# A change to a kernel

A Trainium2 kernel in raw Bass for eight cores. Each change is traced through the code before it is run; then its result is given, and at the end why.

## The inputs

From the reference program:

~~~python
kernel_name = 'mk_sandwich_d1_jaxref_1024_83c07e'
def setup_inputs(seed: int = 0):
    np.random.seed(seed)
    _w = jnp.asarray
    def _L0_attn_setup():
        import jax, jax.numpy as jnp
        import numpy as np
        D_MODEL = 1024
        NUM_HEADS = 16
        WINDOW = 128
        DISP = WINDOW // 2
        SHIFTED = True
        NEG = -9000000000000000.0
        def _create_mask(w):
            m = np.ones((w, w), dtype=np.float32)
            m[:DISP, -DISP:] = 0.0
            m[-DISP:, :DISP] = 0.0
            return jnp.asarray(m)
        key = jax.random.key(seed)
        ks = jax.random.split(key, 5)
        b, s, d = (4, 8192, D_MODEL)
        sc = 1.0 / np.sqrt(d)
        return {'x': jax.random.normal(ks[0], (b, s, d), jnp.float32), 'w_qkv': jax.random.normal(ks[1], (d, 3 * d), jnp.float32) * sc, 'b_qkv': jax.random.normal(ks[2], (3 * d,), jnp.float32) * 0.02, 'w_o': jax.random.normal(ks[3], (d, d), jnp.float32) * sc, 'b_o': jax.random.normal(ks[4], (d,), jnp.float32) * 0.02}
    _L0_attn_in = _L0_attn_setup()
    def _L0_ffn_setup():
        import jax, jax.numpy as jnp
        import numpy as np
        B, S, D = (2, 2048, 1024)
        I = 512
        E = 16
        TOP_K = 2
        def _mlp(x, wg, wu, wd):
            return jnp.einsum('bsi,id->bsd', jax.nn.silu(x @ wg) * (x @ wu), wd)
        key = jax.random.key(seed)
        ks = jax.random.split(key, 10)
        sc_d = 1.0 / np.sqrt(D)
        sc_i = 1.0 / np.sqrt(I)
        return {'x': jax.random.normal(ks[0], (B, S, D), dtype=jnp.float32), 'gate_w': jax.random.normal(ks[1], (D, E), dtype=jnp.float32) * sc_d, 'gate_b': jnp.zeros((E,), dtype=jnp.float32), 'shared_wg': jax.random.normal(ks[2], (D, I), dtype=jnp.float32) * sc_d, 'shared_wu': jax.random.normal(ks[3], (D, I), dtype=jnp.float32) * sc_d, 'shared_wd': jax.random.normal(ks[4], (I, D), dtype=jnp.float32) * sc_i, 'experts_wg': jax.random.normal(ks[5], (E, D, I), dtype=jnp.float32) * sc_d, 'experts_wu': jax.random.normal(ks[6], (E, D, I), dtype=jnp.float32) * sc_d, 'experts_wd': jax.random.normal(ks[7], (E, I, D), dtype=jnp.float32) * sc_i}
    _L0_ffn_in = _L0_ffn_setup()
    _d = {
        "L0_attn_x": _L0_attn_in["x"],
        "L0_attn_w_qkv": _L0_attn_in["w_qkv"],
        "L0_attn_b_qkv": _L0_attn_in["b_qkv"],
        "L0_attn_w_o": _L0_attn_in["w_o"],
        "L0_attn_b_o": _L0_attn_in["b_o"],
        "L0_ffn_gate_w": _L0_ffn_in["gate_w"],
        "L0_ffn_gate_b": _L0_ffn_in["gate_b"],
        "L0_ffn_shared_wg": _L0_ffn_in["shared_wg"],
        "L0_ffn_shared_wu": _L0_ffn_in["shared_wu"],
        "L0_ffn_shared_wd": _L0_ffn_in["shared_wd"],
        "L0_ffn_experts_wg": _L0_ffn_in["experts_wg"],
        "L0_ffn_experts_wu": _L0_ffn_in["experts_wu"],
        "L0_ffn_experts_wd": _L0_ffn_in["experts_wd"],
    }
    _x0 = _d["L0_attn_x"]
    _d["L0_attn_x"] = jax.random.normal(jax.random.fold_in(jax.random.key(seed), 1), (8, 4096, 1024), dtype=_x0.dtype)
    del _x0
    return _d
~~~

## The kernel

This version passes the check below. Parts that the changes do not touch are left out, as marked.

~~~python
from contextlib import ExitStack
import numpy as np
import concourse.bass as bass
import concourse.mybir as mybir
F32 = mybir.dt.float32
HALF = mybir.dt.float16
I32 = mybir.dt.int32
U8 = mybir.dt.uint8
NPHALF = np.float16
AF = mybir.ActivationFunctionType
ALU = mybir.AluOpType
AX = mybir.AxisListType
D = 1024
NE = 16
DI = 512
NQ = 2
ST = 128 * NQ
NSEG = 2 * NQ
NSLOT = 4
# ... lines 20 to 29 stand in the diff
NOB = 3
def build(ntok):
    nc = bass.Bass("TRN2", target_bir_lowering=False)
    NT = ntok // 128
# ... lines 34 to 39 stand in the diff
    wo = nc.dram_tensor("wo", [D, D], F32, kind="ExternalInput")
    gatew = nc.dram_tensor("gatew", [D, NE], F32, kind="ExternalInput")
    swg = nc.dram_tensor("swg", [D, DI], F32, kind="ExternalInput")
    swu = nc.dram_tensor("swu", [D, DI], F32, kind="ExternalInput")
    swd = nc.dram_tensor("swd", [DI, D], F32, kind="ExternalInput")
    ewg = nc.dram_tensor("ewg", [NE, D, DI], F32, kind="ExternalInput")
    ewu = nc.dram_tensor("ewu", [NE, D, DI], F32, kind="ExternalInput")
    ewd = nc.dram_tensor("ewd", [NE, DI, D], F32, kind="ExternalInput")
    bqk = nc.dram_tensor("bqk", [128, 16], F32, kind="ExternalInput")
# ... lines 49 to 55 stand in the diff
    z2h = nc.dram_tensor("z2h", [ntok, D], HALF)
    yh = nc.dram_tensor("yh", [NTILE * 128, D], F32)
    scr = nc.dram_tensor("scr", [NE + 1, 128, NCH * 512], HALF)
    ctx = ExitStack()
# ... lines 60 to 71 stand in the diff
    oh2 = sb("oh2", [128, NT, NE], HALF)
    gw1 = sb("gw1", [128, NT], F32)
    gw2 = sb("gw2", [128, NT], F32)
# ... lines 75 to 77 left out
    idx = sb("idx", [128, NJ], I32)
    t_slot = sb("t_slot", [128, NJ], I32)
    t_src = sb("t_src", [128, NJ], I32)
    t_flag = sb("t_flag", [128, NJ], I32)
# ... lines 82 to 88 left out
    st4 = sb("st4", [128, 6], F32)
    nm4, rstd4, nmr4 = st4[:, 0:2], st4[:, 2:4], st4[:, 4:6]
    ids = cst[:, 0:128]
# ... lines 92 to 107 stand in the diff
    z1_tm = sb("z1_tm", [128, 2, D], HALF, ctx_a)
    z1_fm = sb("z1_fm", [128, 8, ST], HALF, ctx_a)
    qf = sb("qf", [128, 8, ST], HALF, ctx_a)
    kf = sb("kf", [128, 8, ST], HALF, ctx_a)
    vt = sb("vt", [128, NQ, D], HALF, ctx_a)
    of = sb("of", [128, 8, ST], HALF, ctx_a)
    ctx_f = ExitStack()
    bobf = sb("bobf", [128, D], F32, ctx_f)
    ctx_f.close()
    z2_tm = sb("z2_tm", [128, 2, D], HALF, ctx_a)
    sm = sb("sm", [128, 2, 512], F32, ctx_a)
    psb = sb("psb", [128, 2, 512], HALF, ctx_a)
    pts = sb("pts", [128, 2, 512], HALF, ctx_a)
    bvm = sb("bvm", [128, 8, 128], HALF, ctx_a)
    bobs = sb("bobs", [128, D], HALF, ctx_a)
    esel = sb("esel", [128, 128], HALF, ctx_a)
    gatew_sb = sb("gatew_sb", [128, 8, NE], HALF, ctx_a)
    bqk_sb = sb("bqk_sb", [128, 16], F32, ctx_a)
    bqk8 = sb("bqk8", [128, 8], F32, ctx_a)
    bvc = sb("bvc", [128, 8], F32, ctx_a)
    mx = sb("mx", [128, 2, 8], F32, ctx_a)
    ssum = sb("ssum", [128, 8], F32, ctx_a)
    rr = sb("rr", [128, 8], F32, ctx_a)
    glr = sb("glr", [128, 2, GB * NQ, NE], F32, ctx_a)
    gl = sb("gl", [128, GB * NQ, NE], F32, ctx_a)
    ge = sb("ge", [128, GB * NQ, NE], F32, ctx_a)
    m1 = sb("m1", [128, GB * NQ], F32, ctx_a)
    m2 = sb("m2", [128, GB * NQ], F32, ctx_a)
    mi = sb("mi", [128, GB * NQ], F32, ctx_a)
# ... lines 137 to 153 stand in the diff
    posf = sb("posf", [128, 2, NT], F32, ctx_r)
    til_i = sb("til_i", [128, 2, NT], I32, ctx_r)
    row_i = sb("row_i", [128, 2, NT], I32, ctx_r)
    til_f = sb("til_f", [128, 2, NT], F32, ctx_r)
    row_f = sb("row_f", [128, 2, NT], F32, ctx_r)
    ej = sb("ej", [128, NJ], F32, ctx_r)
# ... lines 160 to 165 stand in the diff
    ob = sb("ob", [128, NOB, D], F32, ctx_y)
    sb("slot_room", [128, NCH * 1024], U8, ctx_y)
    y1b = sb("y1b", [128, NYB, D], F32, ctx_y)
    y2b = sb("y2b", [128, NYB, D], F32, ctx_y)
    ctx_y.close()
    psa = ctx.enter_context(nc.psum_tensor("PSA", [128, 8, 512], F32))
    PS = psa.ap()
    PSH = psa.ap().bitcast(HALF)
# ... lines 174 to 178 left out
    s_conv0 = sem("s_conv0")
    s_conv1 = sem("s_conv1")
    s_x = [sem(f"s_xld{i}") for i in range(NX)]
# ... lines 182 to 187 stand in the diff
    s_cvs = sem("s_cvs")
    s_shw = sem("s_shw")
    s_yst = [sem(f"s_yst{i}") for i in range(3)]
    s_y1 = [sem(f"s_y1_{i}") for i in range(NYB)]
    s_y2 = [sem(f"s_y2_{i}") for i in range(NYB)]
    s_x2l = [sem(f"s_x2l{i}") for i in range(NXB)]
# ... lines 194 to 206 left out
    s_ix = sem("s_ix")
# ... lines 208 to 212 left out
    s_su = sem("s_su")
    s_sd = sem("s_sd")
# ... lines 215 to 228 left out
    s_sgs = sem("s_sgs")
# ... lines 230 to 240 left out
    s_oh = sem("s_oh")
    s_tbl = sem("s_tbl")
    s_idx = sem("s_idx")
# ... lines 244 to 247 left out
    s_sh = sem("s_sh")
# ... lines 249 to 261 left out
    def prog_gpsimd(gp):
# ... lines 263 to 289 left out
        for r in range(2):
            gp.wait_ge(s_z2st[r], 16 * (NT // 2))
        gp.wait_ge(s_idx, 1)
        for j in range(NTILE):
            if j >= 4:
                gp.wait_ge(s_zt, j - 3)
            gp.indirect_dma_start(
                out=zt[:, j % 4, :], out_offset=None, in_=z2h[:, :],
                in_offset=bass.IndirectOffsetOnAxis(ap=idx[:, j:j + 1], axis=0)).then_inc(s_zg[j % 4], 16)
# ... lines 299 to 309 left out
        for t in range(NT):
# ... lines 311 to 314 left out
            gp.wait_ge(s_x2l[t % NXB], 16 * n_of(t, NXB))
            gp.tensor_tensor(out=ob[:, t % NOB, :], in0=ob[:, t % NOB, :], in1=x2b[:, t % NXB, :],
                             op=ALU.add).then_inc(s_fin, 1)
    def prog_sync(sp):
# ... lines 319 to 323 left out
        sp.dma_start(out=cst[:, :], in_=consth[:, :]).then_inc(s_cst, 16)
        sp.dma_start(out=bqk_sb[:, :], in_=bqk[:, :]).then_inc(s_cst, 16)
        load_x(2)
        load_x(3)
        sp.dma_start(out=cf[:, :], in_=constf[:, :]).then_inc(s_bias, 16)
        sp.dma_start(out=gbb[:, :], in_=gbrow.ap().broadcast_to([128, NE])).then_inc(s_bias, 16)
        sp.dma_start(out=bvc[:, :], in_=bvcol[:, :]).then_inc(s_bias, 16)
        sp.dma_start(out=bobf[0:1, :], in_=borow[:, :]).then_inc(s_bias, 16)
        sp.dma_start(out=bobf[32:33, :], in_=borow[:, :]).then_inc(s_bias, 16)
        for t in range(4, NX):
            load_x(t)
        for t in range(NT):
# ... lines 336 to 342 stand in the diff
            sp.dma_start(out=x2h[128 * t:128 * (t + 1), :], in_=xr[:, t % NX, :]
                         ).then_inc(s_x2st[t % 4], 16)
            sp.wait_ge(s_z2, t + 1)
            sp.dma_start(out=z2h[128 * t:128 * (t + 1), :], in_=z2_tm[:, t % 2, :]
                         ).then_inc(s_z2st[t % 2], 16)
            if t + NX < NT:
                sp.wait_ge(s_x2st[t % 4], 16 * n_of(t, 4))
                load_x(t + NX)
        sp.wait_ge(s_wo, NT)
        for r in range(4):
# ... lines 353 to 361 stand in the diff
        r_flag = sp.alloc_register("r_flag")
        def reload(j, lo, hi):
            sp.reg_load(r_src, t_src[0:1, j:j + 1])
# ... lines 365 to 367 left out
            v_dst = sp.snap(r_dst, min_val=0, max_val=NSLOT - 1)
            v_flag = sp.snap(r_flag, min_val=0, max_val=1)
            ld = sp.dma_start(
                out=wslot[:, bass.ds(v_dst, 1), 2 * lo:2 * hi].rearrange("p a f -> p (a f)").bitcast(HALF),
                in_=scr[bass.ds(v_src, 1), :, lo:hi].rearrange("a p f -> (a p) f"),
# ... lines 373 to 380 left out
        for j in range(NSTEP + 1):
            if j < NSTEP:
                sp.wait_ge(s_up, j + 1)
                reload(j, 0, 16 * 512).then_inc(s_wg[j % NSLOT], 16)
            if j >= 1:
                sp.wait_ge(s_dn, j)
                reload(j - 1, 16 * 512, NCH * 512).then_inc(s_wd[(j - 1) % NSLOT], 16)
        def load_x2(t):
            sp.dma_start(out=x2b[:, t % NXB, :], in_=x2h[128 * t:128 * (t + 1), :]
                         ).then_inc(s_x2l[t % NXB], 16)
# ... lines 391 to 400 left out
    def prog_tensor(pe):
        def mm8(out, lhs, rhs):
            last = None
            for kc in range(8):
                last = pe.matmul(out, lhs(kc), rhs(kc), start=(kc == 0), stop=(kc == 7))
            return last
        def z1_tr(g, q):
# ... lines 408 to 418 left out
            for c in range(8):
                last = pe.transpose(PSH[:, 4, 128 * c:128 * c + 128],
                                    z1_tm[:, t % 2, 128 * c:128 * c + 128], ids)
            last.then_inc(s_tr1, 1)
        def qk(g, c):
# ... lines 424 to 429 left out
            for which in range(2):
                off = 1024 * which + 128 * c
                last = mm8(PS[:, c % 2, ST * which:ST * which + ST],
                           lambda kc: wqkv_sb[:, kc, off:off + 128], lambda kc: z1_fm[:, kc, :])
            last.then_inc(s_qk, 1)
# ... lines 435 to 443 left out
        def scores(g, p):
# ... lines 445 to 448 left out
            for ci in range(2):
                c = 2 * p + ci
                for s in range(NSEG):
# ... lines 452 to 455 left out
                    last = pe.matmul(PS[64:128, b, o:o + 64],
# ... lines 457 to 459 left out
            last.then_inc(s_s, 1)
        def p_tr(g, p):
# ... lines 462 to 472 left out
            for blk in range(4):
                last = pe.transpose(PSH[:, 4, 128 * blk:128 * blk + 128],
                                    psb[:, p % 2, 128 * blk:128 * blk + 128], ids)
            last.then_inc(s_pt, 1)
        def pv(g, p, parity):
# ... lines 478 to 485 left out
            for ci in range(2):
                c = 2 * p + ci
                for s in range(parity, NSEG, 2):
                    tq = s // 2
                    for hp in range(2):
                        last = pe.matmul(
# ... lines 492 to 497 left out
            last.then_inc(s_pva if parity == 0 else s_pv, 1)
        def out_proj(t, jh):
# ... lines 500 to 510 left out
            for c in range(8):
                last = pe.matmul(PS[:, 6 + jh, :], of[:, c, 128 * q:128 * q + 128],
                                 wo_sb[:, c, 512 * jh:512 * jh + 512], start=False,
                                 stop=(c == 7))
            if jh == 1:
                last.then_inc(s_wo, 1)
        def z2_tr(t):
# ... lines 518 to 521 left out
            elif q == 0:
# ... lines 523 to 526 left out
            for c in range(8):
                last = pe.transpose(PSH[:, 4, 128 * c:128 * c + 128],
                                    z2_tm[:, t % 2, 128 * c:128 * c + 128], ids)
            last.then_inc(s_tr2, 1)
        def gate(g):
            pe.wait_ge(s_yfm, NQ * (g + 1))
            pe.wait_ge(s_x2, NQ * (g + 1))
            if g == 0:
                pe.wait_ge(s_gw, 16)
# ... lines 536 to 542 stand in the diff
        z1_tr(0, 1)
        pe.wait_ge(s_wqkv, 64)
# ... lines 545 to 548 left out
        for i in range(NG + 1):
# ... lines 550 to 619 left out
            if i == 0:
                pe.wait_ge(s_bvm, 1)
                pe.wait_ge(s_wo_ld, 16)
                for jh in range(2):
# ... lines 624 to 657 stand in the diff
            pe.wait_ge(s_zg[j % 4], 16 * n_of(j, 4))
# ... lines 659 to 665 stand in the diff
            last.then_inc(s_zt, 1)
        def weights_of(j):
            pe.reg_load(r_slot, t_slot[0:1, j:j + 1])
            return pe.snap(r_slot, min_val=0, max_val=NSLOT - 1)
        def chunk(v_slot, i):
            ch = wslot[:, bass.ds(v_slot, 1), 1024 * i:1024 * (i + 1)]
# ... lines 672 to 674 left out
        def up_first(j, v_slot):
            pe.wait_ge(s_zfm, j + 1)
            if j < NSLOT:
                for s in range(j + 1):
                    pe.wait_ge(s_w0[s], 16)
            else:
                pe.wait_ge(s_wg[(j - NSLOT) % NSLOT], 16 * n_of(j - NSLOT, NSLOT))
# ... lines 682 to 692 left out
        def up_second(j, v_slot):
            for k in range(4, 8):
                for which in range(2):
                    mm = pe.matmul(PS[:, 2 + 2 * (j % 2) + which, :],
                                   zfm[:, j % 2, 128 * k:128 * k + 128],
                                   chunk(v_slot, 8 * which + k), start=False, stop=(k == 7))
                    pe.free_register(address_of(mm))
            mm.then_inc(s_up, 1)
        def h_tr(j):
# ... lines 702 to 704 left out
            for i in range(4):
                last = pe.transpose(PSH[:, 1, 128 * i:128 * i + 128],
                                    hb[:, j % 2, 128 * i:128 * i + 128], ids)
            last.then_inc(s_ht, 1)
        def down(j, v_slot):
# ... lines 710 to 715 stand in the diff
            else:
                pe.wait_ge(s_idx, 1)
            for half in range(2):
                for i in range(4):
                    mm = pe.matmul(PS[:, 6 + half, :], hfm[:, j % 2, 128 * i:128 * i + 128],
# ... lines 721 to 724 left out
        def forget(v_slot, first):
            n = int(first.name.split("_")[-1])
            pe.free_register(bass.RegisterHandle(f"PE_tmp_{n - 2}", pe.engine))
            pe.free_register(v_slot.val)
# ... lines 729 to 745 left out
        for r in range(NSLOT):
            pe.wait_ge(s_wg[r], 16 * n_of(NSTEP - 1 - (NSTEP - 1 - r) % NSLOT, NSLOT))
            pe.wait_ge(s_wd[r], 16 * n_of(NSTEP - 1 - (NSTEP - 1 - r) % NSLOT, NSLOT))
# ... lines 749 to 765 stand in the diff
            act.wait_ge(s_var[stage], t + 1)
            act.activation(out=rs, in_=mva[:, k, 1:2], func=AF.Ln, bias=epsc[:, 0:1], scale=1.0)
# ... lines 768 to 778 left out
        def ln2(t):
            ps = PS[:, 6:8, :].rearrange("p a b -> p (a b)")
            norm(1, t, rsa[:, 2 + t % 2:3 + t % 2], nma[:, 2 + t % 2:3 + t % 2], ps, ps
                 ).then_inc(s_t2, 1)
        def ln3(t):
            if t >= 2:
                act.wait_ge(s_z2st[t % 2], 16 * (t // 2))
# ... lines 786 to 788 left out
        def copy(out, src):
            return act.activation(out=out, in_=src, func=AF.Identity, bias=0.0, scale=1.0)
        def z1_evac(t):
            act.wait_ge(s_tr1, t + 1)
            if t % 2 == 0 and t >= 2:
                act.wait_ge(s_v, 2 * t)
            copy(z1_fm[:, :, 128 * (t % 2):128 * (t % 2) + 128],
# ... lines 796 to 802 stand in the diff
            if g >= 1:
                act.wait_ge(s_s, 4 * (g - 1) + c // 2 + 1)
            act.activation(out=qf[:, c, :], in_=PS[:, c % 2, 0:ST], func=AF.Identity,
                           bias=bqk8[:, c:c + 1], scale=0.125).then_inc(s_qkev, 1)
            act.activation(out=kf[:, c, :], in_=PS[:, c % 2, ST:2 * ST], func=AF.Identity,
                           bias=bqk_sb[:, 8 + c:9 + c], scale=1.0).then_inc(s_qkev, 1)
        def v_evac(g, vi):
# ... lines 810 to 812 left out
            copy(vt[:, vi // 2, 512 * (vi % 2):512 * (vi % 2) + 512], PS[:, vi % 2, :]
# ... lines 814 to 826 left out
        def logits(g):
# ... lines 828 to 832 left out
            copy(glr[:, n % 2, q0:q0 + NQ, :],
                 PS[:, 6, 0:NQ * NE].rearrange("p (q e) -> p q e", e=NE)).then_inc(s_gl, 1)
# ... lines 835 to 850 left out
        for i in range(NG + 1):
# ... lines 852 to 909 left out
            if nxt:
                v_evac(i + 1, 3)
# ... lines 912 to 924 stand in the diff
                act.wait_ge(s_h, j - 1)
            act.activation(out=gs[:, j % 2, :], in_=PS[:, 2 + 2 * (j % 2), :],
                           func=AF.Silu).then_inc(s_gs, 1)
        silu(0)
        for j in range(NTILE):
# ... lines 930 to 934 left out
            act.activation(out=ysb[:, j % 3, 512:1024], in_=PS[:, 7, :], func=AF.Identity,
# ... lines 936 to 938 left out
            act.dma_start(out=yh[128 * j:128 * (j + 1), :], in_=ysb[:, j % 3, :]
                          ).then_inc(s_yst[j % 3], 16)
        def norm3(t):
            act.wait_ge(s_x2l[t % NXB], 16 * n_of(t, NXB))
# ... lines 943 to 962 left out
        norm3(0)
        for t in range(NT):
# ... lines 965 to 970 stand in the diff
            v.bn_stats(bnst[:, 0, :], src[:, 0:512])
            v.bn_stats(bnst[:, 1, :], src[:, 512:1024])
            v.drain()
            return v.bn_aggr(dst, flat(bnst.ap()))
        def norm_stats(stage, t, src):
# ... lines 976 to 978 left out
            v.tensor_scalar(out=ngm[:, k:k + 1], in0=mva[:, k, 0:1], scalar1=-1.0, scalar2=None,
                            op0=ALU.mult, op1=ALU.bypass).then_inc(s_var[stage], 1)
# ... lines 981 to 988 left out
        def x2_add(t):
            v.wait_ge(s_t2, t + 1)
            x = xr[:, t % NX, :]
            v.tensor_tensor(out=x, in0=PS[:, 6:8, :].rearrange("p a b -> p (a b)"), in1=x,
                            op=ALU.add).then_inc(s_x2, 1)
# ... lines 994 to 1007 left out
        def normalise(g, p):
# ... lines 1009 to 1015 left out
            v.tensor_tensor(out=pr, in0=pr, in1=rr[:, :].unsqueeze(2).broadcast_to([128, 8, 64]),
                            op=ALU.mult).then_inc(s_p, 1)
# ... lines 1018 to 1038 left out
        def gating_bias(n):
            v.wait_ge(s_gl, GB * (n + 1))
            v.drain()
            v.tensor_tensor(out=gl[:, :, :], in0=glr[:, n % 2, :, :],
                            in1=gbb[:, :].unsqueeze(1).broadcast_to([128, nt, NE]),
                            op=ALU.add).then_inc(s_glb, 1)
# ... lines 1045 to 1069 left out
        def gating_count(n):
            for t in range(nt * n, nt * (n + 1)):
                last = v.tensor_tensor(out=cum[:, t + 1, :], in0=cum[:, t, :], in1=cnt[:, t, :],
# ... lines 1073 to 1075 left out
            last.then_inc(s_cnt, 1)
# ... lines 1077 to 1079 left out
        v.tensor_scalar(out=bqk8[:, :], in0=bqk_sb[:, 0:8], scalar1=0.125, scalar2=None,
                        op0=ALU.mult, op1=ALU.bypass).then_inc(s_bq8, 1)
# ... lines 1082 to 1087 left out
        for i in range(NG + 1):
# ... lines 1089 to 1124 left out
            if i == 0:
                v.wait_ge(s_bmm, 1)
                for r in (0, 32):
                    v.tensor_tensor(out=bobf[r:r + 1, :], in0=bobf[r:r + 1, :],
                                    in1=PS[r:r + 1, 6:8, :].rearrange("p a b -> p (a b)"),
                                    op=ALU.add)
# ... lines 1131 to 1138 left out
            if n >= 0:
                if i % GB == 1:
                    gating_bias(n)
                elif i % GB == 2:
                    gating_first(n)
                elif i % GB == 3:
# ... lines 1145 to 1159 stand in the diff
        bt = big[:, 0:NT * NE].rearrange("p (a b) -> p a b", b=NE)
        v.tensor_tensor(out=b32, in0=PS[:, 1, 0:NE].unsqueeze(2).broadcast_to([128, NE, 32]),
                        in1=thr, op=ALU.is_gt)
        v.drain()
        v.tensor_reduce(ntl[:, :], b32, axis=AX.X, op=ALU.add)
        v.drain()
        v.tensor_tensor(out=b16, in0=ntl[:, :].unsqueeze(1).broadcast_to([128, NE, NE]), in1=low,
                        op=ALU.mult)
        v.drain()
        v.tensor_reduce(stt_e[:, :], b16, axis=AX.X, op=ALU.add)
        v.drain()
        v.tensor_tensor(out=end_e[:, :], in0=stt_e[:, :], in1=ntl[:, :], op=ALU.add)
        v.tensor_scalar(out=stt_e[:, :], in0=stt_e[:, :], scalar1=128.0, scalar2=None,
                        op0=ALU.mult, op1=ALU.bypass)
        v.drain()
# ... lines 1175 to 1180 stand in the diff
            v.tensor_reduce(posf[:, k, :], bt, axis=AX.X, op=ALU.add)
            v.drain()
        v.tensor_copy(posi[:, :, :], posf[:, :, :])
        v.drain()
        v.tensor_scalar(out=til_i[:, :, :], in0=posi[:, :, :], scalar1=7, scalar2=None,
                        op0=ALU.arith_shift_right, op1=ALU.bypass)
        v.tensor_scalar(out=row_i[:, :, :], in0=posi[:, :, :], scalar1=127, scalar2=None,
                        op0=ALU.bitwise_and, op1=ALU.bypass)
# ... lines 1189 to 1194 stand in the diff
        v.drain()
        v.tensor_reduce(ej[:, :], bj, axis=AX.X, op=ALU.add)
        v.drain()
        v.tensor_scalar(out=ej[:, :], in0=ej[:, :], scalar1=float(NE - 1), scalar2=None,
                        op0=ALU.min, op1=ALU.bypass)
        v.drain()
        v.tensor_scalar(out=ej_i[:, :], in0=ej[:, :], scalar1=1.0, scalar2=None,
                        op0=ALU.add, op1=ALU.bypass)
        v.tensor_tensor(out=chg[:, 0:NJ - 1], in0=ej[:, 1:NJ], in1=ej[:, 0:NJ - 1],
                        op=ALU.not_equal)
        v.drain()
        v.tensor_scalar(out=ixf[:, :], in0=ej[:, :], scalar1=float(NE - NSLOT) + 0.5,
                        scalar2=None, op0=ALU.is_lt, op1=ALU.bypass)
        v.tensor_scalar(out=t_slot[:, :], in0=ej_i[:, :], scalar1=NSLOT - 1, scalar2=None,
                        op0=ALU.bitwise_and, op1=ALU.bypass)
        v.tensor_scalar(out=t_src[:, :], in0=ej[:, :], scalar1=float(NSLOT),
                        scalar2=float(NE), op0=ALU.add, op1=ALU.min)
# ... lines 1212 to 1247 stand in the diff
                v.wait_ge(s_up, j - 1)
            v.tensor_copy(zfm[:, j % 2, :], PSH[:, 0, 0:D]).then_inc(s_zfm, 1)
        def gate_up(j):
# ... lines 1251 to 1253 left out
            v.tensor_tensor(out=hb[:, j % 2, :], in0=gs[:, j % 2, :],
                            in1=PS[:, 3 + 2 * (j % 2), :], op=ALU.mult).then_inc(s_h, 1)
        def h_evac(j):
# ... lines 1257 to 1259 left out
            v.tensor_copy(hfm[:, j % 2, :], PSH[:, 1, 0:DI]).then_inc(s_hfm, 1)
        def y_evac(j):
# ... lines 1262 to 1264 left out
            v.tensor_copy(ysb[:, j % 3, 0:512], PS[:, 6, :]).then_inc(s_yd, 1)
# ... lines 1266 to 1275 left out
        for t in range(NT):
# ... lines 1277 to 1279 left out
            v.scalar_tensor_tensor(out=a, in0=y1b[:, t % NYB, :], scalar=gw1[:, t:t + 1], in1=a,
                                   op0=ALU.mult, op1=ALU.add)
            v.drain()
            v.wait_ge(s_y2[t % NYB], 16 * n_of(t, NYB))
            v.scalar_tensor_tensor(out=a, in0=y2b[:, t % NYB, :], scalar=gw2[:, t:t + 1], in1=a,
                                   op0=ALU.mult, op1=ALU.add)
            v.drain()
            v.wait_ge(s_sd, t + 1)
            b = 4 + 2 * (t % 2)
            v.tensor_tensor(out=a, in0=flat(PS[:, b:b + 2, :]), in1=a, op=ALU.add).then_inc(s_fa, 1)
            if t >= 2:
                v.wait_ge(s_o, t - 1)
            stats(mv[:, t % 2, :], a)
# ... lines 1293 to 1298 stand in the diff
        block.tensor(prog_tensor)
        block.scalar(prog_scalar)
        block.vector(prog_vector)
    ctx.close()
    return nc
from concourse.bass_utils import run_bass_kernel_spmd
def _permute_wqkv(w_qkv):
    w = np.asarray(w_qkv, np.float32)
    idx = np.zeros(3 * D, np.int64)
    for c in range(8):
        for j in range(128):
            h = 2 * c + (1 if j >= 64 else 0)
            m = j % 64
            idx[128 * c + j] = h * 192 + m
            idx[1024 + 128 * c + j] = h * 192 + 64 + m
    for h in range(16):
        for m in range(64):
            idx[2048 + 64 * h + m] = h * 192 + 128 + m
    return np.ascontiguousarray(w[:, idx])
def _host_layout(b_qkv, b_o, gate_b):
    bqk = np.zeros((128, 16), np.float32)
    b_qkv = np.asarray(b_qkv, np.float32)
    for c in range(8):
        for p in range(128):
            h = 2 * c + (1 if p >= 64 else 0)
            m = p % 64
# ... lines 1325 to 1342 stand in the diff
        gbrow=np.asarray(gate_b, np.float32).reshape(1, NE),
        consth=consth.astype(NPHALF),
        constf=constf,
    )
def kernel(L0_attn_x, L0_attn_w_qkv, L0_attn_b_qkv, L0_attn_w_o, L0_attn_b_o,
           L0_ffn_gate_w, L0_ffn_gate_b, L0_ffn_shared_wg, L0_ffn_shared_wu,
           L0_ffn_shared_wd, L0_ffn_experts_wg, L0_ffn_experts_wu, L0_ffn_experts_wd):
    x = np.ascontiguousarray(np.asarray(L0_attn_x, np.float32))
# ... lines 1351 to 1353 left out
    shared = dict(
        wqkv=_permute_wqkv(L0_attn_w_qkv),
        wo=np.ascontiguousarray(np.asarray(L0_attn_w_o, np.float32)),
        gatew=np.ascontiguousarray(np.asarray(L0_ffn_gate_w, np.float32)),
# ... lines 1358 to 1368 left out
~~~

## The check

Each version is built for the chip and then run in the instruction-level simulator with its race detector on. The run must end, and the outputs must be finite and agree with the reference within bounds. A version can fail by a data race, a semaphore race, a deadlock, NaN or inf, wrong values, a read of memory that it has not written, or a refusal by the build. The simulator fills memory that was never written with NaN and refuses most reads of bytes that still belong to an earlier tile. The race detector takes semaphore waits and drains, with what follows from them, as order. Queue order serves between TensorE's matmuls and transposes, except in the row-tile case below; on another engine it does not order a compute instruction's write after an earlier compute instruction's read, whatever the distance. It also counts as data races, when nothing orders them, two engines on one PSUM bank and 32-partition quadrant, reads included; two matmuls from different row tiles of one tiling mode into one bank and quadrant; and two Pool instructions in which different Q7 cores both read or both write the same 16 partitions, the cores being counted from each operand's start partition. A wait on an engine's compute instruction covers its earlier compute instructions. Most reads of SBUF or PSUM bytes last written under another tensor's name are refused, padding included.

## Change 1, to the kernel above

~~~diff
--- before.py
+++ after.py
@@ -20,10 +20,11 @@
 NCH = 24
 NX = 7
 GB = 4
-C_REV, C_THR, C_LOW, C_J, C_P = 0, 16, 48, 304, 384
-NCF = 385
+C_REV, C_THR, C_LOW = 0, 16, 48
+NCF = 304
 NJ = 80
-NOH = 6
+NOH = 3
+OB = 4
 SH_SLOT = (NE + 1) % NSLOT
 NYB = 5
 NXB = 6
@@ -34,6 +35,7 @@
     NG = NT // NQ
     NTILE = 2 * NT + NE - 1
     NSTEP = NTILE - NSLOT + 1
+    NSB = 16
     NSH = NT
     xh = nc.dram_tensor("x", [ntok, D], F32, kind="ExternalInput")
     wqkv = nc.dram_tensor("wqkv", [D, 3 * D], F32, kind="ExternalInput")
@@ -49,7 +51,7 @@
     bvcol = nc.dram_tensor("bvcol", [128, 8], F32, kind="ExternalInput")
     borow = nc.dram_tensor("borow", [1, D], F32, kind="ExternalInput")
     gbrow = nc.dram_tensor("gbrow", [1, NE], F32, kind="ExternalInput")
-    consth = nc.dram_tensor("consth", [128, 512], HALF, kind="ExternalInput")
+    consth = nc.dram_tensor("consth", [128, 512 + ntok // 128], HALF, kind="ExternalInput")
     constf = nc.dram_tensor("constf", [128, NCF], F32, kind="ExternalInput")
     outh = nc.dram_tensor("out", [ntok, D], F32, kind="ExternalOutput")
     x2h = nc.dram_tensor("x2h", [ntok, D], F32)
@@ -60,12 +62,11 @@
     ctx_a = ExitStack()
     ctx_b = ExitStack()
     ctx_r = ExitStack()
-    ctx_z = ExitStack()
     def sb(name, shape, dt, stack=ctx):
         return stack.enter_context(nc.sbuf_tensor(name, shape, dt))
     def sem(name):
         return ctx.enter_context(nc.semaphore(name))
-    cst = sb("cst", [128, 512], HALF)
+    cst = sb("cst", [128, 512 + ntok // 128], HALF)
     cf = sb("cf", [128, NCF], F32)
     gbb = sb("gbb", [128, NE], F32)
     oh1 = sb("oh1", [128, NT, NE], HALF)
@@ -92,16 +93,7 @@
     ustr = cst[:, 128:256]
     ones = cst[:, 256:384]
     iota = cst[:, 384:512]
-    z2_fm = sb("z2_fm", [128, 8, ntok], HALF, ctx_z)
-    ctx_z.close()
-    zfm = sb("zfm", [128, 2, D], HALF, ctx_z)
-    gs = sb("gs", [128, 2, DI], F32, ctx_z)
-    hb = sb("hb", [128, 2, DI], HALF, ctx_z)
-    hfm = sb("hfm", [128, 2, DI], HALF, ctx_z)
-    ysb = sb("ysb", [128, 3, D], F32, ctx_z)
-    x2b = sb("x2b", [128, NXB, D], F32, ctx_z)
-    ctx_z.close()
-    sb("z2_room", [128, 8, ntok], HALF)
+    val = cst[:, 512:512 + NT]
     wqkv_sb = sb("wqkv_sb", [128, 8, 3 * D], HALF, ctx_a)
     wo_sb = sb("wo_sb", [128, 8, D], HALF, ctx_a)
     xr = sb("xr", [128, NX, D], F32, ctx_a)
@@ -137,17 +129,21 @@
     den = sb("den", [128, GB * NQ], F32, ctx_a)
     cnt = sb("cnt", [128, NT, NE], HALF, ctx_a)
     cum = sb("cum", [128, NT + 1, NE], HALF, ctx_a)
+    z2_fm = sb("z2_fm", [128, NT // 4, 8, 512], HALF, ctx_a)
     ctx_a.close()
     wslot = sb("wslot", [128, NSLOT, NCH * 1024], U8, ctx_b)
-    hss = sb("hss", [128, NT // 4, 4, 512], HALF, ctx_b)
+    hss = sb("hss", [128, 4, 4, 512], HALF, ctx_b)
     zt = sb("zt", [128, 4, D], HALF, ctx_b)
+    x2b = sb("x2b", [128, NXB, D], F32, ctx_b)
+    zfm = sb("zfm", [128, 2, D], HALF, ctx_b)
+    gs = sb("gs", [128, 2, DI], F32, ctx_b)
+    hb = sb("hb", [128, 2, DI], HALF, ctx_b)
+    hfm = sb("hfm", [128, 2, DI], HALF, ctx_b)
+    ysb = sb("ysb", [128, 3, D], F32, ctx_b)
     ctx_b.close()
     sb("route_room", [128, NSLOT, NCH * 1024], U8, ctx_r)
-    sb("route_room2", [128, 12288], U8, ctx_r)
-    big = sb("big", [128, NJ * NE], F32, ctx_r)
+    sb("route_room2", [128, 24576], U8, ctx_r)
     pos = sb("pos", [128, NT, NE], F32, ctx_r)
-    sb("route_room3", [128, 12288 - 4 * (NJ * NE + NT * NE)], U8, ctx_r)
-    ohr = sb("ohr", [128, NOH, 128 + 2 * NJ], HALF, ctx_r)
     ntl = sb("ntl", [128, NE], F32, ctx_r)
     stt_e = sb("stt_e", [128, NE], F32, ctx_r)
     end_e = sb("end_e", [128, NE], F32, ctx_r)
@@ -160,6 +156,12 @@
     ej_i = sb("ej_i", [128, NJ], I32, ctx_r)
     chg = sb("chg", [128, NJ], F32, ctx_r)
     ixf = sb("ixf", [128, NJ], F32, ctx_r)
+    ctx_o = ExitStack()
+    big = sb("big", [128, NJ * NE], F32, ctx_o)
+    ctx_o.close()
+    oh_row = sb("oh_row", [128, NOH, OB, 128], HALF, ctx_r)
+    oh_val = sb("oh_val", [128, NOH, OB, NJ], HALF, ctx_r)
+    oh_til = sb("oh_til", [128, NOH, OB, NJ], HALF, ctx_r)
     ctx_r.close()
     ctx_y = ExitStack()
     acc = sb("acc", [128, NOB, D], F32, ctx_y)
@@ -182,6 +184,7 @@
     s_x2st = [sem(f"s_x2st{i}") for i in range(4)]
     s_z2st = [sem("s_z2st0"), sem("s_z2st1")]
     s_w0 = [sem(f"s_w0_{i}") for i in range(NSLOT)]
+    s_w3d = sem("s_w3d")
     s_wg = [sem(f"s_wg{i}") for i in range(NSLOT)]
     s_wd = [sem(f"s_wd{i}") for i in range(NSLOT)]
     s_zg = [sem(f"s_zg{i}") for i in range(4)]
@@ -336,7 +339,8 @@
             if t == NT - NQ:
                 sp.wait_ge(s_cvs, 48)
                 sp.wait_ge(s_v, 4 * NG)
-                sp.dma_start(out=wslot[:, 0, :].bitcast(HALF), in_=scr[NE]).then_inc(s_shw, 16)
+                sp.dma_start(out=wslot[:, 0, 0:16384].bitcast(HALF), in_=scr[NE][:, 0:8192]
+                             ).then_inc(s_shw, 16)
                 sp.wait_ge(s_conv0, 16 * 3 * (NSLOT - 1))
                 sp.dma_start(out=wslot[:, 1, :].bitcast(HALF), in_=scr[0]).then_inc(s_w0[0], 16)
             sp.wait_ge(s_x2, t + 1)
@@ -353,9 +357,12 @@
             sp.wait_ge(s_x2st[r], 16 * (NT // 4))
         sp.dma_start(out=wslot[:, 2, :].bitcast(HALF), in_=scr[1]).then_inc(s_w0[1], 16)
         sp.dma_start(out=wslot[:, 3, :].bitcast(HALF), in_=scr[2]).then_inc(s_w0[2], 16)
-        sp.wait_ge(s_su, NSH)
         sp.wait_ge(s_conv1, 16 * 3 * (NE - NSLOT + 1))
-        sp.dma_start(out=wslot[:, 0, :].bitcast(HALF), in_=scr[3]).then_inc(s_w0[3], 16)
+        sp.dma_start(out=wslot[:, 0, 16384:24576].bitcast(HALF), in_=scr[3][:, 8192:12288]
+                     ).then_inc(s_w3d, 16)
+        sp.wait_ge(s_su, NSB)
+        sp.dma_start(out=wslot[:, 0, 0:16384].bitcast(HALF), in_=scr[3][:, 0:8192]
+                     ).then_inc(s_w0[3], 16)
         sp.wait_ge(s_tbl, 1)
         r_src = sp.alloc_register("r_src")
         r_dst = sp.alloc_register("r_dst")
@@ -536,7 +543,7 @@
             for q in range(NQ):
                 t = NQ * g + q
                 last = mm8(PS[:, 6, NE * q:NE * q + NE],
-                           lambda kc: z2_fm[:, kc, 128 * t:128 * t + 128],
+                           lambda kc: z2_fm[:, t // 4, kc, 128 * (t % 4):128 * (t % 4) + 128],
                            lambda kc: gatew_sb[:, kc, :])
             last.then_inc(s_gate, 1)
         z1_tr(0, 0)
@@ -624,34 +631,43 @@
                     last = mm8(PS[:, 6 + jh, :], lambda c: bvm[:, c, :],
                                lambda c: wo_sb[:, c, 512 * jh:512 * jh + 512])
                 last.then_inc(s_bmm, 1)
-        def shared_up(gi):
+        def shared_up(gi, slot, bank):
             sg, i = gi // 4, gi % 4
             if gi >= 2:
                 pe.wait_ge(s_sh, gi - 1)
             for which in range(2):
                 base = 8192 * which + 256 * i
-                last = mm8(PS[:, 2 + 2 * (gi % 2) + which, :],
-                           lambda k: wslot[:, 0, base + 1024 * k:base + 1024 * k + 256].bitcast(HALF),
-                           lambda k: z2_fm[:, k, 512 * sg:512 * sg + 512])
+                last = mm8(PS[:, bank + which, :],
+                           lambda k: wslot[:, slot, base + 1024 * k:base + 1024 * k + 256].bitcast(HALF),
+                           lambda k: z2_fm[:, sg, k, :])
             last.then_inc(s_su, 1)
         pe.wait_ge(s_shw, 16)
         pe.wait_ge(s_yfm, NT)
         pe.wait_ge(s_sub, 4 * NG)
         pe.wait_ge(s_of, 4 * NG)
-        shared_up(0)
+        shared_up(0, 0, 2)
+        shared_up(1, 0, 4)
         pe.wait_ge(s_cnt, NG // GB)
         pe.wait_ge(s_vev, 4 * NG)
         pe.matmul(PS[:, 0, :], ustr, flat(cnt[:, :, :]), start=True, stop=False)
         pe.matmul(PS[:, 0, :], ones, flat(cum[:, 0:NT, :]), start=False, stop=True)
         pe.matmul(PS[:, 1, 0:NE], ones, cum[:, NT, :], start=True, stop=True).then_inc(s_rank, 1)
-        shared_up(1)
-        for gi in range(2, NSH):
-            for i in range(3 * (gi - 2), min(3 * (gi - 1), 2 * NT)):
-                pe.wait_ge(s_oh, i + 1)
-                pe.matmul(PS[:, 6, 0:2 * NJ], ohr[:, i % NOH, 0:128],
-                          ohr[:, i % NOH, 128:128 + 2 * NJ],
-                          start=(i == 0), stop=(i == 2 * NT - 1)).then_inc(s_ix, 1)
-            shared_up(gi)
+        def token_of_row(n):
+            pe.wait_ge(s_oh, n + 1)
+            for q in range(OB):
+                t = (OB * n + q) % NT
+                lhs = oh_row[:, n % NOH, q, :]
+                last = pe.matmul(PS[:, 6, 0:NJ], lhs, oh_val[:, n % NOH, q, :],
+                                 start=(OB * n + q == 0), stop=(OB * n + q == 2 * NT - 1))
+                if t >= 16:
+                    last = pe.matmul(PS[:, 7, 0:NJ], lhs, oh_til[:, n % NOH, q, :],
+                                     start=(OB * n + q == 16), stop=(OB * n + q == 2 * NT - 1))
+            last.then_inc(s_ix, 1)
+        for gi in range(2, NSB):
+            shared_up(gi, 0, 2 + 2 * (gi % 2))
+            if 4 <= gi < 12:
+                token_of_row(2 * (gi - 4))
+                token_of_row(2 * (gi - 4) + 1)
         r_slot = pe.alloc_register("r_slot")
         pe.wait_ge(s_tbl, 1)
         def z_tr(j):
@@ -659,7 +675,7 @@
             if j >= 1:
                 pe.wait_ge(s_zfm, j)
             else:
-                pe.wait_ge(s_sh, NSH)
+                pe.wait_ge(s_sh, NSB)
             for c in range(8):
                 last = pe.transpose(PSH[:, 0, 128 * c:128 * c + 128],
                                     zt[:, j % 4, 128 * c:128 * c + 128], ids)
@@ -710,6 +726,8 @@
             pe.wait_ge(s_hfm, j + 1)
             if j >= NSLOT:
                 pe.wait_ge(s_wd[(j - NSLOT) % NSLOT], 16 * n_of(j - NSLOT, NSLOT))
+            if j == NSLOT - 1:
+                pe.wait_ge(s_w3d, 16)
             if j >= 1:
                 pe.wait_ge(s_yd, j)
                 pe.wait_ge(s_ya, j)
@@ -749,17 +767,24 @@
         pe.wait_ge(s_h, NTILE)
         pe.wait_ge(s_yd, NTILE)
         pe.wait_ge(s_ya, NTILE)
-        for t in range(NT):
+        def shared_down(t):
             if t >= 2:
                 pe.wait_ge(s_fa, t - 1)
+            pe.wait_ge(s_sh, 4 * (t // 4 + 1))
             for half in range(2):
                 for i in range(4):
                     ch = 1024 * (16 + 2 * i + half)
                     last = pe.matmul(PS[:, 4 + 2 * (t % 2) + half, :],
-                                     hss[:, t // 4, i, 128 * (t % 4):128 * (t % 4) + 128],
+                                     hss[:, t // 4 % 4, i, 128 * (t % 4):128 * (t % 4) + 128],
                                      wslot[:, SH_SLOT, ch:ch + 1024].bitcast(HALF),
                                      start=(i == 0), stop=(i == 3))
             last.then_inc(s_sd, 1)
+        for t in range(0, NT, 2):
+            shared_down(t)
+            shared_down(t + 1)
+            if 4 <= t < 20:
+                shared_up(NSB + t - 4, SH_SLOT, 0)
+                shared_up(NSB + t - 3, SH_SLOT, 2)
     def prog_scalar(act):
         def norm(stage, t, rs, nm, src, dst):
             k = 2 * stage + t % 2
@@ -796,7 +821,7 @@
                  PSH[:, 4, :].rearrange("p (a c) -> p a c", c=128)).then_inc(s_z1fm, 1)
         def z2_evac(t):
             act.wait_ge(s_tr2, t + 1)
-            copy(z2_fm[:, :, 128 * t:128 * t + 128],
+            copy(z2_fm[:, t // 4, :, 128 * (t % 4):128 * (t % 4) + 128],
                  PSH[:, 4, :].rearrange("p (a c) -> p a c", c=128)).then_inc(s_yfm, 1)
         def qk_evac(g, c):
             act.wait_ge(s_qk, 8 * g + c + 1)
@@ -912,13 +937,14 @@
             if i > GB and i % GB == 1:
                 gate_exp(i // GB - 1)
         gate_exp(NG // GB - 1)
-        for gi in range(NSH):
+        def shared_silu(gi, bank):
             act.wait_ge(s_su, gi + 1)
-            if gi == 20:
-                for r in range(2):
-                    act.wait_ge(s_z2st[r], 16 * (NT // 2))
-            act.activation(out=hss[:, gi // 4, gi % 4, :], in_=PS[:, 2 + 2 * (gi % 2), :],
+            if gi >= NSB:
+                act.wait_ge(s_sd, 4 * ((gi - NSB) // 4 + 1))
+            act.activation(out=hss[:, gi // 4 % 4, gi % 4, :], in_=PS[:, bank, :],
                            func=AF.Silu).then_inc(s_sgs, 1)
+        for gi in range(NSB):
+            shared_silu(gi, 2 + 2 * (gi % 2))
         def silu(j):
             act.wait_ge(s_up, j + 1)
             if j >= 2:
@@ -965,6 +991,9 @@
             if t + 1 < NT:
                 norm3(t + 1)
             norm4(t)
+            if t % 2 == 0 and 4 <= t < 20:
+                shared_silu(NSB + t - 4, 0)
+                shared_silu(NSB + t - 3, 2)
     def prog_vector(v):
         def stats(dst, src):
             v.drain()
@@ -1145,15 +1174,21 @@
                     gating_second(n)
                 else:
                     gating_count(n)
+        def shared_gate_up(gi, bank):
+            h = hss[:, gi // 4 % 4, gi % 4, :]
+            v.wait_ge(s_sgs, gi + 1)
+            v.tensor_tensor(out=h, in0=h, in1=PS[:, bank, :], op=ALU.mult).then_inc(s_sh, 1)
         n = NG // GB - 1
         gating_bias(n)
         gating_first(n)
+        shared_gate_up(0, 3)
         gating_second(n)
         gating_count(n)
+        shared_gate_up(1, 5)
         v.wait_ge(s_rank, 1)
         thr = cf[:, C_THR:C_THR + 32].unsqueeze(1).broadcast_to([128, NE, 32])
         low = cf[:, C_LOW:C_LOW + NE * NE].rearrange("p (a b) -> p a b", b=NE)
-        jj = cf[:, C_J:C_J + NJ].unsqueeze(2).broadcast_to([128, NJ, NE])
+        jj = iota[:, 0:NJ].unsqueeze(2).broadcast_to([128, NJ, NE])
         b32 = big[:, 0:NE * 32].rearrange("p (a b) -> p a b", b=32)
         b16 = big[:, 0:NE * NE].rearrange("p (a b) -> p a b", b=NE)
         bj = big[:, :].rearrange("p (a b) -> p a b", b=NE)
@@ -1175,6 +1210,7 @@
         v.tensor_tensor(out=pos[:, :, :], in0=PS[:, 0, :].rearrange("p (t e) -> p t e", e=NE),
                         in1=stt_e[:, :].unsqueeze(1).broadcast_to([128, NT, NE]), op=ALU.add)
         v.drain()
+        shared_gate_up(2, 3)
         for k, oh in enumerate((oh1, oh2)):
             v.tensor_tensor(out=bt, in0=oh[:, :, :], in1=pos[:, :, :], op=ALU.mult)
             v.drain()
@@ -1189,6 +1225,34 @@
         v.drain()
         v.tensor_copy(til_f[:, :, :], til_i[:, :, :])
         v.tensor_copy(row_f[:, :, :], row_i[:, :, :])
+        v.drain()
+        shared_gate_up(3, 5)
+        def one_hot(n):
+            k, t, r = OB * n // NT, OB * n % NT, n % NOH
+            if n >= NOH:
+                v.wait_ge(s_ix, n - NOH + 1)
+            v.tensor_tensor(out=oh_til[:, r, :, :],
+                            in0=iota[:, 0:NJ].unsqueeze(1).broadcast_to([128, OB, NJ]),
+                            in1=til_f[:, k, t:t + OB].unsqueeze(2).broadcast_to([128, OB, NJ]),
+                            op=ALU.is_equal)
+            v.tensor_tensor(out=oh_row[:, r, :, :],
+                            in0=iota.unsqueeze(1).broadcast_to([128, OB, 128]),
+                            in1=row_f[:, k, t:t + OB].unsqueeze(2).broadcast_to([128, OB, 128]),
+                            op=ALU.is_equal)
+            v.drain()
+            v.tensor_tensor(out=oh_val[:, r, :, :], in0=oh_til[:, r, :, :],
+                            in1=val[:, t:t + OB].unsqueeze(2).broadcast_to([128, OB, NJ]),
+                            op=ALU.mult).then_inc(s_oh, 1)
+        for gi in range(4, 12):
+            one_hot(2 * (gi - 4))
+            one_hot(2 * (gi - 4) + 1)
+            shared_gate_up(gi, 3 + 2 * (gi % 2))
+        v.wait_ge(s_ix, 2 * NT // OB)
+        v.tensor_scalar(out=ixf[:, :], in0=PS[:, 7, 0:NJ], scalar1=2048.0, scalar2=None,
+                        op0=ALU.mult, op1=ALU.bypass)
+        v.drain()
+        v.tensor_tensor(out=idx[:, :], in0=PS[:, 6, 0:NJ], in1=ixf[:, :],
+                        op=ALU.add).then_inc(s_idx, 1)
         v.drain()
         v.tensor_tensor(out=bj, in0=jj, in1=end_e[:, :].unsqueeze(1).broadcast_to([128, NJ, NE]),
                         op=ALU.is_ge)
@@ -1212,36 +1276,8 @@
         v.drain()
         v.tensor_tensor(out=t_flag[:, 0:NJ - 1], in0=chg[:, 0:NJ - 1], in1=ixf[:, 0:NJ - 1],
                         op=ALU.mult).then_inc(s_tbl, 1)
-        def one_hot(i):
-            k, t, r = i // NT, i % NT, i % NOH
-            if i >= NOH:
-                v.wait_ge(s_ix, i - NOH + 1)
-            v.tensor_scalar(out=ohr[:, r, 0:128], in0=iota, scalar1=row_f[:, k, t:t + 1],
-                            scalar2=None, op0=ALU.is_equal, op1=ALU.bypass)
-            v.tensor_scalar(out=ohr[:, r, 128:128 + NJ], in0=iota[:, 0:NJ],
-                            scalar1=til_f[:, k, t:t + 1], scalar2=cf[:, C_P:C_P + 1],
-                            op0=ALU.is_equal, op1=ALU.mult)
-            v.tensor_scalar(out=ohr[:, r, 128 + NJ:128 + 2 * NJ], in0=iota[:, 0:NJ],
-                            scalar1=til_f[:, k, t:t + 1], scalar2=float(t),
-                            op0=ALU.is_equal, op1=ALU.mult)
-            v.drain().then_inc(s_oh, 1)
-        def shared_gate_up(gi):
-            h = hss[:, gi // 4, gi % 4, :]
-            v.wait_ge(s_sgs, gi + 1)
-            v.tensor_tensor(out=h, in0=h, in1=PS[:, 3 + 2 * (gi % 2), :],
-                            op=ALU.mult).then_inc(s_sh, 1)
-        for gi in range(NSH):
-            if 3 * gi < 2 * NT:
-                for i in range(3 * gi, min(3 * gi + 3, 2 * NT)):
-                    one_hot(i)
-            elif 3 * gi < 2 * NT + 3:
-                v.wait_ge(s_ix, 2 * NT)
-                v.tensor_scalar(out=ixf[:, :], in0=PS[:, 6, NJ:2 * NJ], scalar1=128.0,
-                                scalar2=None, op0=ALU.mult, op1=ALU.bypass)
-                v.drain()
-                v.tensor_tensor(out=idx[:, :], in0=PS[:, 6, 0:NJ], in1=ixf[:, :],
-                                op=ALU.add).then_inc(s_idx, 1)
-            shared_gate_up(gi)
+        for gi in range(12, NSB):
+            shared_gate_up(gi, 3 + 2 * (gi % 2))
         def z_evac(j):
             v.wait_ge(s_zt, j + 1)
             if j >= 2:
@@ -1293,6 +1329,9 @@
             v.drain()
             v.tensor_scalar(out=nm4[:, t % 2:t % 2 + 1], in0=mv[:, t % 2, 0:1], scalar1=-1.0,
                             scalar2=None, op0=ALU.mult, op1=ALU.bypass).then_inc(s_var[3], 1)
+            if t % 2 == 1 and 5 <= t < 21:
+                shared_gate_up(NSB + t - 5, 1)
+                shared_gate_up(NSB + t - 4, 3)
     with nc.Block() as block:
         block.sync(prog_sync)
         block.gpsimd(prog_gpsimd)
@@ -1325,18 +1364,17 @@
             bqk[p, c] = b_qkv[h * 192 + m]
             bqk[p, 8 + c] = b_qkv[h * 192 + 64 + m]
     bv = np.concatenate([b_qkv[h * 192 + 128:h * 192 + 192] for h in range(16)])
-    consth = np.zeros((128, 512), np.float32)
+    consth = np.zeros((128, 544), np.float32)
     consth[:, 0:128] = np.eye(128)
     consth[:, 128:256] = np.triu(np.ones((128, 128)), 1)
     consth[:, 256:384] = 1.0
     consth[:, 384:512] = np.arange(128)[None, :]
+    consth[:, 512:544] = 128 * (np.arange(32) % 16)[None, :] + np.arange(128)[:, None]
     constf = np.zeros((128, NCF), np.float32)
     constf[:, C_REV:C_REV + NE] = NE - np.arange(NE)
     constf[:, C_THR:C_THR + 32] = 128.0 * np.arange(32)
     constf[:, C_THR] = -1.0
     constf[:, C_LOW:C_LOW + NE * NE] = np.tril(np.ones((NE, NE)), -1).reshape(1, -1)
-    constf[:, C_J:C_J + NJ] = np.arange(NJ)
-    constf[:, C_P] = np.arange(128)
     return dict(
         bqk=bqk, bvcol=np.ascontiguousarray(bv.reshape(8, 128).T),
         borow=np.asarray(b_o, np.float32).reshape(1, D),
~~~

### Trace

1. The diff in order.
 - Constants: `C_J`, `C_P` go, `NCF` 304, `NOH` 3, `OB` 4, `NSB` 16. `cst` and `consth` grow to 544 columns.
 - The `ctx_z` overlay goes. `z2_fm` becomes `[128, 8, 8, 512]` at the end of `ctx_a`. `hss` becomes a ring of four. `x2b`, `zfm`, `gs`, `hb`, `hfm`, `ysb` join `ctx_b`.
 - `ctx_r`: `route_room2` is 24576, `big` shares bytes with the new `oh_row`, `oh_val`, `oh_til`.
 - Sync: slot 0 takes only the shared gate/up bytes; expert 3 comes in two pieces, `s_w3d` new.
 - Tensor: `shared_up(gi, slot, bank)`, `token_of_row` into banks 6 and 7, 16 shared groups deferred to the last loop in banks 0 to 3.
 - Scalar: `shared_silu`. Vector: `shared_gate_up` spread out, `one_hot` over four tiles, idx before the tables. Host: the `val` columns.

2. Space. Relative to the start of `ctx_a`: `wqkv_sb` 49152, `wo_sb` to 65536, `xr` to 94208, `z1_tm` 98304, `z1_fm` 102400, `qf` 106496, `kf` 110592, `vt` 114688, `of` 118784, `z2_tm` 122880, `sm` 126976, `psb` 129024, `pts` 131072, `bvm` 133120, `bobs` 135168, small ones to 138112, `cnt` 139136, `cum` 140192, `z2_fm` 205728. The old peak was the 65536-byte `z2_room` plus the same 140192. The base changes by +64 (`cst`) and −324 (`cf`). The new peak is 260 bytes lower than one that fits, apart from padding.

3. Does `ctx_b` reach live `z2_fm`? `wslot` 98304, `hss` 114688, `zt` 122880, `x2b` 147456, `zfm` 151552, `gs` 155648, `hb` 157696, `hfm` 159744, `ysb` 172032. `z2_fm` group 4 starts at 140192 + 4·8192 = 172960, so groups 4 to 7 survive with 928 bytes between. Groups 0 to 3 are overwritten: `zfm` after `s_zt`, `gs` after `s_up`, both behind the early `shared_up` calls in TensorE order. `load_x2` follows `sp.wait_ge(s_su, NSB)` and `sp.wait_ge(s_tbl, 1)` on the sync queue.

4. `ctx_r`: rooms to 122880, `pos` 124928, three [16] tiles 125120, five position tiles 126400, four [80] tiles 127680. `big` ends at 132800; `oh_row` 130752, `oh_val` 132672, `oh_til` 134592. `zt` ends at 122880, so early gathers miss all of it; `cnt` and `cum` lie above. `sm`, `psb`, `pts`, `bvm`, `bobs` lie beneath, and DVE writes only after `s_rank`, behind their ACT and TensorE uses. `x2b` covers the region, but `s_tbl` is on the last DVE access there.

5. `big` against the one-hots. `bt` is reduced and drained before `one_hot(0)`. `bj` is written after `v.wait_ge(s_ix, 16)` and a drain. One-hot ring: n=3 waits `s_ix` ≥ 1, n=15 waits 13, each the release of row n−3. `s_oh` rides on the `oh_val` write and covers the two earlier writes. A drain separates `oh_til` from its reader, and later drains separate that read from its reuse.

6. Index values. `val` is 128·(t%16)+p, at most 2047, exact in fp16. Bank 7 counts tokens with t ≥ 16, times 2048. Bank 6 starts at item 0, bank 7 at item 16 (n=4, q=0), both stop at 63; item 48 accumulates. Each start clears only its own bank. Unused rows give 0. Could bank 7 still be in use? `x2_add` is earlier DVE work, and `s_oh` follows it. `down(0)` waits `s_idx` before overwriting 6 and 7.

7. `shared_up(1, 0, 4)` now precedes the rank matmuls. Bank 4's last evacuation is covered by `s_yfm` NT; the `s_of` and `s_sub` waits stand before it. The layout of attention's bank 5 is in left-out lines, but `s_of` 4·NG covers the attention output evacuation.

8. Early-phase cycle? DVE `gating_first`, then `shared_gate_up(0, 3)` needs `s_sgs` 1: ACT's `gate_exp` needs only `gating_bias`, and TensorE issues groups 0 and 1 before waiting `s_cnt`. Group 4 waits `s_sh` 3, given before `one_hot(0)`. `one_hot(3)` needs token row 0, issued after group 4. Group 11 waits `s_sh` 10, and DVE has finished group 10 before its `s_ix` 16 wait. Group 14 waits 13, reached after the tables. No cycle.

9. Slot 0. The last gate/up read ends at 8192+768+7168+256 = 16384, so the DMA into 16384:24576 cannot touch it. The lower part waits `s_su` 16. Its upper destination formerly held `wqkv_sb`, released by `s_v` 4·NG. Expert 3 first occurs at step 3 at the earliest, since `C_THR` = −1 gives each expert a tile. `down(3)` waits `s_w3d`. A reload of that slot's down bytes follows `s_dn` of an expert-3 tile, hence that wait.

10. Late weights. Expert 12 reloads source 16 into slot (12+1)&3 = 1 = `SH_SLOT`, both pieces. Its last tile is at most 75, within `NSTEP` 76. All `s_wg` and `s_wd` are awaited. `ctx_y` keeps 24576:49152 as `slot_room` and ends at 90112, below `hss`.

11. Late loop. t=4: downs 4, 5, then groups 16 (banks 0, 1) and 17 (banks 2, 3). Bank 0 and 1 readers are closed by the `s_zfm` and `s_hfm` waits, 2 and 3 by `s_h` NTILE. Group 18 waits `s_sh` 17, group 19 waits 18: the pair's prior readers are done. ACT group 16 waits `s_sd` 4, so tiles 0 to 3 have read ring slot 0; group 20 waits 8 and group 28 waits 16, at TensorE t=16 where 18 have been issued.

12. Late cycle? ACT at t=4 has done `norm3(5)` and `norm4(4)` before group 16. TensorE reaches it after `s_fa` 4. DVE finishes t=5, needing `s_o` 4, then gates 16 and 17. `down(7)` needs `s_fa` 6, which DVE gave before gating. Last: TensorE and ACT t=18, DVE t=19, groups 30 and 31; `down(28)` waits `s_sh` 32. Counts match. ACT and DVE read different banks, and the downs use 4 to 7. The bodies of `norm3` and `norm4` are partly left out.

13. Operands: tensor_tensor with broadcasts and mixed fp16/fp32 inputs into SBUF are plain VectorE forms. No Pool instruction is added.

14. Weighing: no fault was found. The riskiest new access is the late `shared_silu` into the `hss` ring with the late read of `z2_fm` groups 4 to 7; `act.wait_ge(s_sd, 4 * ((gi - NSB) // 4 + 1))` and the 928-byte gap close them. The forecast is a pass, with some risk left in unprinted lines.

Verdict before the run: it passes the check (chance of passing: 82 in 100).

### Result

The version passed the check. It also gave the right result on a Trainium2 chip.

## Why change 1 passed

A near version failed with a semaphore race:

~~~text
SemaphoreRace: PE (I-13005) waits for semaphore $123 s_w0_3 >= 16, which can be met by SP (I-251) (incremented it to 16) and also by SP (I-253) (incremented it to 32): on hardware the wait may pass after either.
~~~

From that version to this one:

~~~diff
--- before.py
+++ after.py
@@ -185,4 +185,5 @@
     s_z2st = [sem("s_z2st0"), sem("s_z2st1")]
     s_w0 = [sem(f"s_w0_{i}") for i in range(NSLOT)]
+    s_w3d = sem("s_w3d")
     s_wg = [sem(f"s_wg{i}") for i in range(NSLOT)]
     s_wd = [sem(f"s_wd{i}") for i in range(NSLOT)]
@@ -359,5 +360,5 @@
         sp.wait_ge(s_conv1, 16 * 3 * (NE - NSLOT + 1))
         sp.dma_start(out=wslot[:, 0, 16384:24576].bitcast(HALF), in_=scr[3][:, 8192:12288]
-                     ).then_inc(s_w0[3], 16)
+                     ).then_inc(s_w3d, 16)
         sp.wait_ge(s_su, NSB)
         sp.dma_start(out=wslot[:, 0, 0:16384].bitcast(HALF), in_=scr[3][:, 0:8192]
@@ -726,4 +727,6 @@
             if j >= NSLOT:
                 pe.wait_ge(s_wd[(j - NSLOT) % NSLOT], 16 * n_of(j - NSLOT, NSLOT))
+            if j == NSLOT - 1:
+                pe.wait_ge(s_w3d, 16)
             if j >= 1:
                 pe.wait_ge(s_yd, j)
~~~

The place where this version could most easily break is expert 3's weights in slot 0, now loaded by two DMAs: the down bytes 16384:24576 first, then the gate/up bytes 0:16384 after `sp.wait_ge(s_su, NSB)`.

Here `s_w0[3]` has one increment of 16, on the gate/up DMA. So `pe.wait_ge(s_w0[s], 16)` in `up_first(3)` can only mean that this piece landed. The down piece has its own `s_w3d`, awaited by `if j == NSLOT - 1: pe.wait_ge(s_w3d, 16)` before the down matmuls of step 3.

In the near version both DMAs incremented `s_w0[3]`. The message says so: the PE wait for `s_w0_3 >= 16` could be met by I-251 (to 16) or I-253 (to 32). By issue order these are likely the down and gate/up DMAs. After 16, the matmuls may start on gate/up bytes not yet loaded.

The deciding rule, that a DMA's increment which a wait for another DMA's increment does not count must be ordered after that wait or after the increments that it counts, comes from the message and the check. The Trainium skill's DMA page supports it for the chip: two DMAs in flight on one semaphore can fill each other's count, so a wait below their total does not tell which data has landed, and each transfer in flight should have its own semaphore. This version ran correctly on the chip; the near version's harm there is not run.

The trace in hindsight. Step 9 comes nearest to the deciding place: it gives the slot 0 split at 16384 and says "`down(3)` waits `s_w3d`". It never counts the increments on `s_w0[3]`, one of 16 here and two in the near version, so the risk that failed there was closed only in part. Step 14 named the `hss` ring and the late `z2_fm` read instead. Steps 7, 11 and 12 leaned on left-out lines (attention's use of bank 5, the readers of banks 0 and 1, the bodies of `norm3` and `norm4`); the pass settles those doubts for the check, and the chip run gave the right result.

To carry over. When one DMA load is split into two that land at different times, count the increments on each completion semaphore and check that every consumer's wait counts the piece it reads, and that each increment it does not count is ordered after the wait or after the increments it counts.
